# A change to a kernel

A Trainium2 kernel in raw Bass. Each change is traced through the code before it is run; then its result is given, and at the end why.

## The inputs

From the reference program:

~~~python
kernel_name = 'mk_macaron_d1_jaxref_r8_7745a9'
~~~

The reference program's inputs, by name, type and shape:

~~~text
L0_attn_x: float32 [8, 1024, 128]
L0_attn_Wq: float32 [128, 128]
L0_attn_bq: float32 [128]
L0_attn_Wk: float32 [128, 128]
L0_attn_bk: float32 [128]
L0_attn_Wv: float32 [128, 128]
L0_attn_bv: float32 [128]
L0_attn_Wo: float32 [128, 128]
L0_attn_bo: float32 [128]
L0_ffn_wqkv: float32 [2, 128, 1536]
L0_ffn_q_scale: float32 [2, 64]
L0_ffn_k_scale: float32 [2, 64]
L0_ffn_wo: float32 [2, 512, 128]
L0_ffn_ln_g: float32 [2, 128]
L0_ffn_ln_b: float32 [2, 128]
L0_ffn_w1: float32 [2, 128, 682]
L0_ffn_b1: float32 [2, 682]
L0_ffn_w2: float32 [2, 341, 128]
L0_ffn_b2: float32 [2, 128]
~~~

## The kernel

This version passes the check below. Parts that the changes do not touch are left out, as marked.

~~~python
from contextlib import ExitStack
import numpy as np
import concourse.bass as bass
from concourse import mybir
F32 = mybir.dt.float32
BF16 = mybir.dt.bfloat16
ACT = mybir.ActivationFunctionType
ALU = mybir.AluOpType
AX_X = mybir.AxisListType.X
P = 128
HEADS, DH, WIN = 8, 64, 64
INNER = HEADS * DH
HALF = P // 2
DEPTH = 2
LAYERS = 2 * DEPTH
HID = int(P * 4 * 2 / 3)
HID_CHUNKS = [(c, min(P, HID - c)) for c in range(0, HID, P)]
GROUP = 4
GCOLS = GROUP * P
QK_SCALE = 8.0
MASKED = -1e30
HD1 = DH + 1
BANK = 512
KT = WIN + P
VU = P + 3
# ... lines 26 to 33 left out
    cos, sin = np.cos(freqs), np.sin(freqs)
# ... lines 35 to 39 left out
def window_masks():
    i = np.arange(P)[:, None] % WIN
    j = np.arange(P)[None, :]
    open_ = (j >= i) & (j <= i + WIN)
    first = open_ & (j >= WIN)
    return np.stack([np.tile(np.where(m, 0.0, MASKED), (1, 4)) for m in (first, open_)]).astype(np.float32)
class Tile:
    def __init__(self, L, row, n, m):
        self.L, self.row, self.n, self.m = L, row, n, m
class Group:
    def __init__(self, L, row, n, pairs, i):
        self.L, self.row, self.n, self.pairs, self.i = L, row, n, pairs, i
class Query:
    def __init__(self, k, n, m, par):
        self.k, self.n, self.m, self.par = k, n, m, par
def wait(engine, semaphore, value):
    if value > 0:
        engine.wait_ge(semaphore, value)
def before(t, k, times=1):
    return times * (t.n + 1 - k)
def macaron(nc, x_in, wq_in, bq_in, wk_in, bk_in, wv_in, bv_in, wo_att_in, bo_in,
            wqkv_in, qs_in, ks_in, wo_in, lng_in, lnb_in, w1_in, b1_in, w2_in, b2_in,
            rot_in, mask_in, id_in, out):
    B, N, D = x_in.shape
    MT = N // P
    NT = B * MT
    NG = NT // GROUP
    NP = NG // 2
    NC = len(HID_CHUNKS)
# ... lines 69 to 71 left out
    with ExitStack() as ctx:
        sb = lambda n, s, dt=F32: ctx.enter_context(nc.sbuf_tensor(n, s, dt))
        sem = lambda n: ctx.enter_context(nc.semaphore(n))
        X = sb("X", [P, NT, D])
        Y = sb("Y", [P, NT, D])
        ident = sb("ident", [P, P])
        neg_half = sb("neg_half", [P, 16])
        ones_row = sb("ones_row", [1, P])
        psum = ctx.enter_context(nc.psum_tensor("psum", [P, 8 * BANK], F32))
        def bank(i, lo=0, hi=BANK, rows=slice(0, P)):
            return psum[rows, i * BANK + lo:i * BANK + hi]
# ... lines 83 to 91 left out
        qks = sb("qks", [P, 2, DH])
        rot = sb("rot", [P, 4, MT, DH])
        cos = sb("cos", [P, MT, 2, DH])
        sin = sb("sin", [P, MT, 2, DH])
        mask = sb("mask", [P, 2, BANK], BF16)
        windows16 = sb("windows16", [P, P], BF16)
        hT = sb("hT", [P, MT * P + 1])
        sq = sb("sq", [P, 2 * INNER])
        ssq = sb("ssq", [P, 16])
        ssq_floor = sb("ssq_floor", [P, 16])
        rnorm = sb("rnorm", [P, 16])
        qk_cos = sb("qk_cos", [P, 2, 2 * INNER])
        qk_sin = sb("qk_sin", [P, 2, 2 * INNER])
        qkr = sb("qkr", [P, 2 * INNER])
        qT = sb("qT", [P, 2, 4, P])
        kT = sb("kT", [P, 4, 4, KT])
        v = sb("v", [P, 4, HEADS, HD1])
        vprev = sb("vprev", [P, 4, HEADS, HD1])
        neg_max = sb("neg_max", [P, HEADS])
# ... lines 111 to 117 left out
        ln_moments = sb("ln_moments", [P, 8, 2])
        ln_rstd = sb("ln_rstd", [P, 8])
# ... lines 120 to 146 left out
        bo_all = sb("bo_all", [P, P])
        g_out = sb("g_out", [P, 2, P])
        qoff = sb("qoff", [P, 1])
        uoff = sb("uoff", [P, 3])
        shift = sb("shift", [P, 2, MT, 3])
        top = sb("top", [P, 2])
        bias_top = sb("bias_top", [P, 2])
        g_rsum = sb("g_rsum", [P, 2])
        (ident_in, consts_in, consts_done, wa_in, w1_in_sem, w2_in_sem, scales_in, b1_psum, tables_ready,
         w1g_ready, b1_ready, staged_T, hT_ready, qk_psum, v_psum, sq_ready, v_ready, ssq_ready, floor_ready,
         rnorm_ready, rot_ready, sum_ready, qkr_ready, qkT_psum, qT_ready, kT_ready,
         scores_ready, max_ready, probs_ready, probsT_psum, probsT_ready,
         pv_ready, rsum_ready, o_ready, oT_psum, oT_ready, attn_ready, x1_ready,
         stats_ready, var_ready, eps_ready, rstd_ready, z_ready, zT_psum, zT_ready, ag_psum,
         gate_ready, hid_ready, mlp_ready, y_ready, half_ready, zero_row,
         ln_stat, ln_var, ln_eps, ln_root, ln_ready, stored) = map(sem, """ident_in consts_in consts_done wa_in
         w1_in_sem w2_in_sem scales_in b1_psum tables_ready w1g_ready b1_ready staged_T hT_ready qk_psum v_psum
         sq_ready v_ready ssq_ready floor_ready rnorm_ready rot_ready sum_ready qkr_ready
         qkT_psum qT_ready kT_ready scores_ready max_ready probs_ready probsT_psum probsT_ready
         pv_ready rsum_ready o_ready oT_psum oT_ready attn_ready x1_ready stats_ready
         var_ready eps_ready rstd_ready z_ready zT_psum zT_ready ag_psum gate_ready hid_ready
         mlp_ready y_ready half_ready zero_row ln_stat ln_var ln_eps ln_root ln_ready stored""".split())
        (w_in, wt_psum, wt_ready, fold_psum, fold_ready, xT_psum, xT_ready, proj_psum, proj_ready, vo_psum,
         vo_ready, shift_ready, ones_done, g_scores, th_half_ready, th_full_ready, mix_ready, theta_ready,
         top_ready, bias_ready, g_probs_ready, pT_psum, pT_ready, out_psum, g_rsum_ready, g_o, x_ready) = map(
            sem, """w_in wt_psum wt_ready fold_psum fold_ready xT_psum xT_ready proj_psum proj_ready vo_psum
            vo_ready shift_ready ones_done g_scores th_half_ready th_full_ready mix_ready theta_ready
            top_ready bias_ready g_probs_ready pT_psum pT_ready out_psum g_rsum_ready g_o x_ready""".split())
        loaded = [sem(f"loaded{b}") for b in range(B)]
        vprev_ready = [sem(f"vprev_ready{i}") for i in range(4)]
        h_in = [sem(f"h_in{i}") for i in range(3)]
        heads = lambda t: t.rearrange("p (h d) -> p h d", d=DH)
        def tile_at(L, row):
            return Tile(L, row, L * NT + row, row % MT) if 0 <= row < NT else None
        def group_at(L, row):
            return Group(L, row, L * NG + row, L * NP + row // 2, row % 2) if 0 <= row < NG else None
        def query_at(k):
            return Query(k, k // MT, k % MT, k // MT % 2) if 0 <= k < NT else None
        def over(L):
            return L % DEPTH < DEPTH - 1
        def fills(L, g):
            return over(L) and g - NG >= -4
        def program(local_slot, mlp_slot, global_slot):
            for L in range(LAYERS):
                for s in range(-4 if L == 0 else 0, NT + 2):
                    local_slot(L, s)
                for g in range(1, NG):
                    mlp_slot(L, g)
                if L == DEPTH - 1:
                    for k in range(-1, NT + 3):
                        global_slot(k)
        def early_tile(k):
            return k - NT - 3
        PIECES = [[("x", 0)], [("x", 1)], [("p", 0)], [("p", 1)], [("o", 0)], [("o", 1)], [("o", 2)], []]
        FIRST = {NG - 6: [("w", 0)], NG - 5: [("w", 1)], NG - 4: [("x", 0), ("x", 1)], NG - 3: [("p", 0), ("p", 1)],
                 NG - 2: [("o", 0), ("o", 1)], NG - 1: [("o", 2)]}
        VALUES = [range(0, 3), range(3, 6), range(6, MT)]
        def first_pieces(L, g):
            return FIRST.get(g, []) if L == DEPTH - 1 else []
        def next_pieces(k):
            return [(k // MT + 1,) + piece for piece in PIECES[k % MT]] if 0 <= k < NT - MT else []
        def piece_bank(n):
            return 7 if n else 0
        def two_pairs_from(L):
            return NG - 4 if over(L) else NG - 6 if L < LAYERS - 1 else NG
        def pair(L, g, c):
            k = 3 * (g - two_pairs_from(L)) + c
            if k >= 0:
                return ((2, 3), (4, 5))[k % 2], 3 if k < 2 else 2
            if g == 0:
                return ((0, 1), (4, 6), (0, 1))[c], None
            return ((2, 3), (4, 5), (0, 1))[c], 3
        def x_bank(t):
            return 4 if t.row >= 5 else 1 if t.L else 6
        def v_bank(t):
            return 0 if t.L and t.row < 3 else 5
        def qT_bank(t):
            return 1 if t.L and t.row < 2 else 5
        def norm_units(L, s):
            lo = 2 * (s + 4) + 6
            if L % DEPTH:
                return None
            if s < 0:
                return range(lo, lo + 2)
            return range(s + 14, s + 15) if 0 <= s and s + 14 < NT else None
        block = ctx.enter_context(nc.Block())
        @block.sync
        def _(sp):
            def load_rows(b):
                sp.dma_start(X[:, b * MT:(b + 1) * MT, :], x_rows[b]).then_inc(loaded[b], 16)
            def load_scales(L):
                i = L % DEPTH
                wait(sp, tables_ready, 4 * L)
                sp.dma_start(qks[:, 0, :], qs_in[i:i + 1, :].partition_broadcast(P)).then_inc(scales_in, 16)
                sp.dma_start(qks[:, 1, :], ks_in[i:i + 1, :].partition_broadcast(P)).then_inc(scales_in, 16)
            def load_projections(L):
                i = L % DEPTH
                wait(sp, v_psum, NT * L)
                sp.dma_start(wqkv[:], wqkv_in[i]).then_inc(wa_in, 16)
                wait(sp, attn_ready, NT * L)
                sp.dma_start(wo[:], wo_in[i].rearrange("(c p) n -> p c n", p=P)).then_inc(wa_in, 16)
            def load_gates(L):
                i = L % DEPTH
                wait(sp, w1g_ready, L)
                wait(sp, b1_ready, 2 * L)
                sp.dma_start(w1[:], w1_in[i]).then_inc(w1_in_sem, 16)
                for c, (lo, size) in enumerate(HID_CHUNKS):
                    for half in range(2):
                        sp.dma_start(b1[0:size, half, c:c + 1],
                                     b1_in[i:i + 1, half * HID + lo:half * HID + lo + size]
                                     .rearrange("o p -> p o")).then_inc(w1_in_sem, 16)
                sp.dma_start(lng[:], lng_in[i:i + 1, :].rearrange("o p -> p o")).then_inc(w1_in_sem, 16)
                sp.dma_start(lnb[:], lnb_in[i:i + 1, :].rearrange("o p -> p o")).then_inc(w1_in_sem, 16)
            def load_output(L):
                i = L % DEPTH
                wait(sp, mlp_ready, NG * L)
                for c, (lo, size) in enumerate(HID_CHUNKS):
                    sp.dma_start(w2[0:size, c, :], w2_in[i, lo:lo + size, :]).then_inc(w2_in_sem, 16)
                sp.dma_start(w2[size:size + 1, c, :], b2_in[i:i + 1, :]).then_inc(w2_in_sem, 16)
            def load_tokens(L, p):
                pairs = L * NP + p
                if pairs == DEPTH * NP:
                    sp.wait_ge(zero_row, 1)
                wait(sp, z_ready, 2 * GROUP * (pairs - 2))
                wait(sp, x1_ready, L * NT + MT * (p + 1))
                dst, src = h[:, pairs % 3], Y[:, p * MT:(p + 1) * MT, :]
                done = h_in[pairs % 3]
                sp.dma_start(dst[:, :, 0:HALF], src[:, :, 0:HALF]).then_inc(done, 16)
                sp.dma_start(dst[1:P, :, HALF:P], src[0:P - 1, :, HALF:P]).then_inc(done, 16)
                sp.dma_start(dst[0:1, 1:MT, HALF:P], src[P - 1:P, 0:MT - 1, HALF:P]).then_inc(done, 16)
            def load_global():
                sp.wait_ge(pv_ready, NT * DEPTH)
                for i, t in enumerate((wq_in, wk_in, wv_in, wo_att_in)):
                    sp.dma_start(w_att[:, i, :], t).then_inc(w_in, 16)
                for i, t in enumerate((bq_in, bk_in, bv_in)):
                    sp.dma_start(bias[:, i:i + 1], t.rearrange("(p o) -> p o", o=1)).then_inc(w_in, 16)
                sp.dma_start(bo, bo_in.rearrange("(o p) -> o p", o=1)).then_inc(w_in, 16)
            def store(b):
                sp.wait_ge(half_ready, NG + 2 * (b + 1))
                sp.dma_start(out_rows[b], X[:, b * MT:(b + 1) * MT, :]).then_inc(stored, 16)
            def local_slot(L, s):
                if t := tile_at(L, s + 3):
                    wait(sp, v_ready, before(t, 0))
                    sp.dma_start(vprev[WIN:P, t.m % 4], v[0:WIN, t.m % 4]).then_inc(vprev_ready[t.m % 4], 16)
                    lo = v[WIN:P, (t.m - 1) % 4] if t.m else v[0:WIN, 0]
                    sp.dma_start(vprev[0:WIN, t.m % 4], lo).then_inc(vprev_ready[t.m % 4], 16)
                if s == 2:
                    load_output(L)
                if s in (NT - 16, NT - 12, NT - 8):
                    load_tokens(L, (s - NT + 16) // 4)
# ... lines 297 to 309 left out
            def global_slot(k):
                if early_tile(k) >= -4:
                    local_slot(DEPTH, early_tile(k))
            load_rows(0)
            sp.dma_start(ident[:], id_in).then_inc(ident_in, 16)
            sp.dma_start(rot[:], rot_in.rearrange("t (m p) d -> p t m d", p=P)).then_inc(consts_in, 16)
            load_scales(0)
            load_projections(0)
            load_rows(1)
            sp.dma_start(mask32, mask_in.rearrange("t p c -> p t c")).then_inc(consts_in, 16)
            load_gates(0)
            for b in range(2, B):
                load_rows(b)
            sp.wait_ge(consts_done, 3)
            program(local_slot, mlp_slot, global_slot)
            store(B - 1)
            sp.wait_ge(stored, 16 * B)
        @block.gpsimd
        def _(pool):
            def root(t):
                wait(pool, floor_ready, before(t, 0))
                wait(pool, qkr_ready, before(t, 1))
                nc.gpsimd.tensor_tensor(rnorm[:], ssq_floor[:], neg_half[:], ALU.pow).then_inc(rnorm_ready, 1)
            def total(t):
                wait(pool, rot_ready, before(t, 0, 6))
                both = qk_cos[:, t.m % 2, :]
                nc.gpsimd.tensor_tensor(both, both, qk_sin[:, t.m % 2, :], ALU.add).then_inc(sum_ready, 1)
            def deviation(L, p):
                pairs = L * NP + p
                wait(pool, eps_ready, pairs + 1)
                wait(pool, z_ready, 2 * GROUP * (pairs - 1))
                nc.gpsimd.tensor_tensor(rstd[:, pairs % 2, :], var_eps[:, pairs % 2, :], neg_half[:, 0:MT],
                                        ALU.pow).then_inc(rstd_ready, 1)
            def normalise(T, rows):
                n, q = len(rows), T % 8
                pool.wait_ge(ln_var, T + n)
                nc.gpsimd.tensor_scalar(ln_rstd[:, q:q + n], ln_moments[:, q:q + n, 1], 1e-5, None,
                                        ALU.add).then_inc(ln_eps, 1)
                units.append(T)
                pool.wait_ge(ln_eps, len(units))
                nc.gpsimd.tensor_tensor(ln_rstd[:, q:q + n], ln_rstd[:, q:q + n], neg_half[:, 0:n],
                                        ALU.pow).then_inc(ln_root, 1)
                pool.wait_ge(ln_root, len(units))
                for i, row in enumerate(rows):
                    nc.gpsimd.tensor_scalar(Y[:, row, :], X[:, row, :], ln_moments[:, q + i, 0:1],
                                            ln_rstd[:, q + i:q + i + 1], ALU.subtract, ALU.mult).then_inc(ln_ready, 1)
            units = []
            def local_slot(L, s):
                if t := tile_at(L, s + 4):
                    root(t)
                    total(t)
                if rows := norm_units(L, s):
                    normalise(2 * NT * (L // DEPTH) + rows[0], rows)
                if s == NT - 3:
                    deviation(L, 0)
                if s == NT - 1:
                    deviation(L, 1)
            def halves(L, g):
                if L == DEPTH - 1 and (t := group_at(L, g)):
                    normalise(NT + t.row * GROUP, range(t.row * GROUP, (t.row + 1) * GROUP))
            def mlp_slot(L, g):
                if fills(L, g):
                    local_slot(L + 1, g - NG)
                halves(L, g - 2)
                if g % 2 == 1 and (g + 3) // 2 < NP:
                    deviation(L, (g + 3) // 2)
            def global_slot(k):
                if k <= 0:
                    halves(DEPTH - 1, NG - 1 + k)
                if NT - 4 <= k < NT - 1:
                    lo = 2 * (k - NT + 4)
                    normalise(2 * NT + lo, range(lo, lo + 2))
                if early_tile(k) >= -4:
                    local_slot(DEPTH, early_tile(k))
            pool.wait_ge(consts_done, 2)
            for lo in (0, 2, 4):
                normalise(lo, range(lo, lo + 2))
            program(local_slot, mlp_slot, global_slot)
        @block.scalar
        def _(act):
            def exponents(t, i):
                act.wait_ge(max_ready, 2 * t.n + i + 1)
                wait(act, probsT_psum, before(t, 1, 2))
                if t.row == 0 and t.L == DEPTH:
                    act.wait_ge(out_psum, NT)
                for c in range(4 * i, 4 * i + 4):
                    last = nc.scalar.activation(probs[:, c * P:(c + 1) * P], bank(3 + i, (c % 4) * P, (c % 4 + 1) * P),
                                                ACT.Exp, bias=neg_max[:, c:c + 1])
                last.then_inc(probs_ready, 1)
            def squares(t, i):
                act.wait_ge(qk_psum, 2 * t.n + i + 1)
                wait(act, ssq_ready, before(t, 1))
                nc.scalar.activation(sq[:, i * INNER:(i + 1) * INNER], bank(i), ACT.Square).then_inc(sq_ready, 1)
            def tokens(t):
                wait(act, staged_T, before(t, 0))
                wait(act, v_psum, before(t, MT - 1))
                x = x_bank(t)
                nc.scalar.copy(hT[0:HALF, t.m * P:(t.m + 1) * P], bank(x, 0, P, slice(0, HALF))).then_inc(hT_ready, 1)
                nc.scalar.copy(hT[HALF:P, t.m * P + 1:(t.m + 1) * P + 1],
                               bank(x, 0, P, slice(HALF, P))).then_inc(hT_ready, 1)
            def outputs(t):
                wait(act, oT_psum, before(t, 0))
                wait(act, attn_ready, before(t, 1))
                nc.scalar.copy(oT, bank(5)).then_inc(oT_ready, 1)
            def values(t):
                wait(act, v_psum, before(t, 0))
                wait(act, pv_ready, before(t, 4))
                if u := tile_at(t.L, t.row - 3):
                    act.wait_ge(vprev_ready[u.m % 4], 32 * (u.n // 4 + 1))
                nc.scalar.copy(v[:, t.m % 4, :, 0:DH], heads(bank(v_bank(t)))).then_inc(v_ready, 1)
            def weights(t, i):
                cols = slice(i * BANK, (i + 1) * BANK)
                act.wait_ge(probsT_psum, 2 * t.n + i + 1)
                wait(act, pv_ready, before(t, 1))
                nc.scalar.copy(probsT[:, cols], bank(6 + i)).then_inc(probsT_ready, 1)
            def rotated(t):
                wait(act, scores_ready, before(t, 2))
                if t.row == 0 and t.L == DEPTH:
                    act.wait_ge(out_psum, NT)
                act.wait_ge(qkT_psum, 2 * t.n + 1)
                src = bank(0).rearrange("p (c n) -> p c n", n=P)
                nc.scalar.copy(kT[:, (t.m + 1) % 4, :, 0:WIN], src[:, :, WIN:P]).then_inc(kT_ready, 1)
                nc.scalar.copy(kT[:, t.m % 4, :, WIN:KT], src).then_inc(kT_ready, 1)
                act.wait_ge(qkT_psum, 2 * t.n + 2)
                nc.scalar.copy(qT[:, t.m % 2].rearrange("p c n -> p (c n)"), bank(qT_bank(t))).then_inc(qT_ready, 1)
            def normal(t):
                act.wait_ge(zT_psum, t.n + 1)
                wait(act, ag_psum, 3 * t.n)
                nc.scalar.copy(zT, bank(7 if t.row else 0)).then_inc(zT_ready, 1)
            def gated(t, c):
                size = HID_CHUNKS[c][1]
                act.wait_ge(ag_psum, 3 * t.n + c + 1)
                wait(act, hid_ready, 3 * t.n + c - 2)
                if c == 0:
                    act.wait_ge(b1_ready, 2 * t.L + 2)
                nc.scalar.activation(gate[c][0:size, :], bank(pair(t.L, t.row, c)[0][1], rows=slice(0, size)),
                                     ACT.Gelu, bias=b1g[0:size, 1, c:c + 1]).then_inc(gate_ready, 1)
# ... lines 447 to 513 left out
            def global_slot(k):
# ... lines 515 to 536 left out
                if t := query_at(k - 1):
                    wait(act, out_psum, t.k - 1)
                    if t.k == 0:
                        act.wait_ge(mlp_ready, NG * DEPTH)
                    for i in range(2):
                        wait(act, pT_psum, 2 * t.k + i + 1)
# ... lines 543 to 549 left out
        def _(dve):
            def tables(L):
                dve.wait_ge(scales_in, 32 * (L + 1))
                for t in range(2):
                    nc.vector.tensor_tensor(cos[:, :, t, :], rot[:, t], qks[:, t:t + 1, :].to_broadcast([P, MT, DH]),
                                            ALU.mult).then_inc(tables_ready, 1)
                for e in range(2):
                    for t in range(2):
# ... lines 558 to 563 left out
            def gate_weights(L):
                dve.wait_ge(w1_in_sem, 16 * 9 * (L + 1))
                wait(dve, ag_psum, 3 * NG * L)
                nc.vector.tensor_scalar(w1g[:], w1[:], lng[:, 0:1], None, ALU.mult).then_inc(w1g_ready, 1)
            def gate_biases(L):
                dve.wait_ge(b1_psum, L + 1)
                wait(dve, gate_ready, 3 * NG * L)
                pb = bank(7, 0, 6).rearrange("p (h c) -> p h c", h=2)
                nc.vector.tensor_tensor(b1g[:, :, 0:2], b1[:, :, 0:2], pb[:, :, 0:2], ALU.add).then_inc(b1_ready, 1)
                last = HID_CHUNKS[-1][1]
                nc.vector.tensor_tensor(b1g[0:last, :, 2:3], b1[0:last, :, 2:3], pb[0:last, :, 2:3],
                                        ALU.add).then_inc(b1_ready, 1)
            def sin_part(t, i):
                x, y = (a.rearrange("p (h e d) -> p h e d", h=HEADS, e=2)
                        for a in (bank(i), qk_sin[:, t.m % 2, i * INNER:(i + 1) * INNER]))
                for e in range(2):
                    lo = e * (DH // 2)
                    nc.vector.tensor_tensor(
                        y[:, :, e, :], x[:, :, 1 - e, :],
                        sin[:, t.m, i:i + 1, lo:lo + DH // 2].to_broadcast([P, HEADS, DH // 2]),
                        ALU.mult).then_inc(rot_ready, 1)
            def cos_part(t, i):
                nc.vector.tensor_tensor(heads(qk_cos[:, t.m % 2, i * INNER:(i + 1) * INNER]), heads(bank(i)),
                                        cos[:, t.m, i:i + 1, :].to_broadcast([P, HEADS, DH]),
                                        ALU.mult).then_inc(rot_ready, 1)
            def maxima(t):
                for i in range(2):
                    s = bank(3 + i).rearrange("p (h k) -> p h k", k=P)
                    wait(dve, scores_ready, before(t, 0))
                    wait(dve, probs_ready, before(t, 1, 2))
                    nc.vector.tensor_reduce(neg_max[:, 4 * i:4 * i + 4], s, AX_X, ALU.max,
                                            negate=True).then_inc(max_ready, 1)
            def sums(t):
                wait(dve, pv_ready, before(t, 0))
                wait(dve, o_ready, before(t, 1, 2))
                for i, bk in enumerate((7, 2)):
                    pv = bank(bk, 0, 4 * HD1).rearrange("p (h d) -> p h d", d=HD1)
                    nc.vector.reciprocal(rsum[:, 4 * i:4 * i + 4], pv[:, :, DH]).then_inc(rsum_ready, 1)
            def shares(t):
                dve.wait_ge(rsum_ready, 2 * t.n + 2)
                wait(dve, oT_psum, before(t, 1))
                for i, bk in enumerate((7, 2)):
                    pv = bank(bk, 0, 4 * HD1).rearrange("p (h d) -> p h d", d=HD1)
                    nc.vector.tensor_tensor(
                        heads(o)[:, 4 * i:4 * i + 4, :], pv[:, :, 0:DH],
                        rsum[:, 4 * i:4 * i + 4].unsqueeze(2).to_broadcast([P, 4, DH]),
                        ALU.mult).then_inc(o_ready, 1)
            def norms(t):
                wait(dve, rnorm_ready, before(t, 0))
                wait(dve, sum_ready, before(t, 0))
                wait(dve, qkT_psum, before(t, 1, 2))
                nc.vector.tensor_tensor(heads(qkr[:]), heads(qk_cos[:, t.m % 2, :]),
                                        rnorm[:].unsqueeze(2).to_broadcast([P, 16, DH]),
                                        ALU.mult).then_inc(qkr_ready, 1)
            def queries(t):
                dve.wait_ge(sq_ready, 2 * t.n + 1)
                wait(dve, sum_ready, before(t, 2))
                wait(dve, qkr_ready, before(t, 2))
                if t.row == 0:
                    dve.wait_ge(tables_ready, 4 * t.L + 4)
                    if t.L == DEPTH:
                        dve.wait_ge(g_scores, NT)
                sin_part(t, 0)
                cos_part(t, 0)
            def keys(t):
                dve.wait_ge(sq_ready, 2 * t.n + 2)
                cos_part(t, 1)
                wait(dve, floor_ready, before(t, 1))
                nc.vector.tensor_reduce(ssq[:], sq[:].rearrange("p (h d) -> p h d", d=DH), AX_X,
                                        ALU.add).then_inc(ssq_ready, 1)
                sin_part(t, 1)
                wait(dve, ssq_ready, before(t, 0))
                wait(dve, rnorm_ready, before(t, 1))
                nc.vector.tensor_scalar_max(ssq_floor[:], ssq[:], 1e-24).then_inc(floor_ready, 1)
            def add_heads(t):
                wait(dve, attn_ready, before(t, 0))
                nc.vector.tensor_tensor(Y[:, t.row, :], bank(3, 0, P), Y[:, t.row, :], ALU.add).then_inc(x1_ready, 1)
            def statistics(L, p):
                pairs = L * NP + p
                hp, q = h[:, pairs % 3], pairs % 2
                dve.wait_ge(h_in[pairs % 3], 48 * (pairs // 3 + 1))
                for m in range(MT):
                    nc.vector.bn_stats(stats[:, m, :], hp[:, m, :]).then_inc(stats_ready, 1)
                dve.wait_ge(stats_ready, MT * (pairs + 1))
                me, se, mo, so = (stats[:, :, i] for i in (1, 2, 4, 5))
                nc.vector.tensor_scalar(half_even[:], me, 0.5, None, ALU.mult).then_inc(var_ready, 1)
                nc.vector.tensor_tensor(spread[:], se, so, ALU.add).then_inc(var_ready, 1)
                dve.wait_ge(var_ready, 6 * pairs + 2)
                nc.vector.scalar_tensor_tensor(out=mean[:, q], in0=mo, scalar=0.5, in1=half_even[:],
                                               op0=ALU.mult, op1=ALU.add).then_inc(var_ready, 1)
                nc.vector.scalar_tensor_tensor(out=half_diff[:], in0=mo, scalar=-0.5, in1=half_even[:],
                                               op0=ALU.mult, op1=ALU.add).then_inc(var_ready, 1)
                nc.vector.tensor_scalar(spread_eps[:], spread[:], 1.0 / P, 1e-5, ALU.mult, ALU.add).then_inc(var_ready, 1)
                dve.wait_ge(var_ready, 6 * pairs + 5)
                nc.vector.tensor_tensor(half_diff_sq[:], half_diff[:], half_diff[:], ALU.mult).then_inc(var_ready, 1)
                dve.wait_ge(var_ready, 6 * pairs + 6)
                wait(dve, rstd_ready, pairs - 1)
                nc.vector.tensor_tensor(var_eps[:, q], half_diff_sq[:], spread_eps[:], ALU.add).then_inc(eps_ready, 1)
            def centre(t):
                dve.wait_ge(rstd_ready, t.pairs + 1)
                wait(dve, zT_psum, t.n - 1)
                for k in range(GROUP):
                    m = t.i * GROUP + k
                    nc.vector.tensor_scalar(z[:, t.i, k, :], h[:, t.pairs % 3, m, :], mean[:, t.pairs % 2, m:m + 1],
                                            rstd[:, t.pairs % 2, m:m + 1], ALU.subtract, ALU.mult).then_inc(z_ready, 1)
            def product(t, c):
                size = HID_CHUNKS[c][1]
                dve.wait_ge(gate_ready, 3 * t.n + c + 1)
                wait(dve, mlp_ready, t.n - 1)
                nc.vector.scalar_tensor_tensor(
                    out=hid[c][0:size, t.i, :], in0=bank(pair(t.L, t.row, c)[0][0], rows=slice(0, size)),
                    scalar=b1g[0:size, 0, c:c + 1], in1=gate[c][0:size, :],
                    op0=ALU.add, op1=ALU.mult).then_inc(hid_ready, 1)
            def moments(T, rows):
                for i, row in enumerate(rows):
                    wait(dve, ln_var, T + i - 7)
                    nc.vector.bn_stats(ln_stats[:, (T + i) % 8, :], X[:, row, :]).then_inc(ln_stat, 1)
                for i, row in enumerate(rows):
                    dve.wait_ge(ln_stat, T + i + 1)
                    wait(dve, ln_ready, T + i - 7)
                    nc.vector.bn_aggr(ln_moments[:, (T + i) % 8, :], ln_stats[:, (T + i) % 8, :]).then_inc(ln_var, 1)
            def half_done(t):
                done = t.L // DEPTH * NG + t.row
                dve.wait_ge(y_ready, t.n + 1)
                xs, ys = (a[:, t.row * GROUP:(t.row + 1) * GROUP, :].rearrange("p m d -> p (m d)") for a in (X, Y))
                nc.vector.scalar_tensor_tensor(out=xs, in0=ys, scalar=0.5, in1=xs, op0=ALU.mult,
                                               op1=ALU.add).then_inc(half_ready, 1)
                if t.L < LAYERS - 1:
                    dve.wait_ge(half_ready, done + 1)
                    moments(NT + t.row * GROUP, range(t.row * GROUP, (t.row + 1) * GROUP))
            def residual(t):
                dve.wait_ge(mlp_ready, t.n + 1)
                y = Y[:, t.row * GROUP:(t.row + 1) * GROUP, :].rearrange("p m d -> p (m d)")
                nc.vector.tensor_tensor(y, bank(6), y, ALU.add).then_inc(y_ready, 1)
                if t.L % DEPTH == DEPTH - 1:
                    half_done(t)
# ... lines 700 to 804 left out
            def global_slot(k):
# ... lines 806 to 842 left out
                if early_tile(k) >= -4:
                    local_slot(DEPTH, early_tile(k))
            nc.vector.memset(neg_half[:], -0.5).then_inc(consts_done, 1)
            nc.vector.memset(ones_row[:], 1.0).then_inc(consts_done, 1)
            dve.wait_ge(loaded[0], 16)
            for lo in (0, 2, 4):
                moments(lo, range(lo, lo + 2))
            nc.vector.memset(v[:, :, :, DH:HD1], 1.0).then_inc(consts_done, 1)
            nc.vector.memset(hT[HALF:P, 0:1], 0.0).then_inc(consts_done, 1)
            nc.vector.memset(h[0:1, :, 0, HALF:P], 0.0).then_inc(consts_done, 1)
            nc.vector.memset(hid2[:], 1.0).then_inc(consts_done, 1)
            dve.wait_ge(ident_in, 16)
            for w in range(2):
                nc.vector.tensor_tensor(windows16[:, w * WIN:(w + 1) * WIN], ident[:, 0:WIN], ident[:, WIN:P],
                                        ALU.add).then_inc(consts_done, 1)
            dve.wait_ge(consts_in, 32)
            tables(0)
            nc.vector.tensor_copy(mask[:], mask32).then_inc(consts_done, 1)
            program(local_slot, mlp_slot, global_slot)
            residual(group_at(LAYERS - 1, NG - 2))
            residual(group_at(LAYERS - 1, NG - 1))
        @block.tensor
        def _(pe):
            def gate_offsets(L):
                pe.wait_ge(w1_in_sem, 16 * 9 * (L + 1))
                wait(pe, zT_ready, NG * L)
                if L == DEPTH:
                    pe.wait_ge(vo_ready, 3 * B)
                for half in range(2):
                    for c, (lo, size) in enumerate(HID_CHUNKS):
                        col = half * 3 + c
                        last = nc.tensor.matmul(bank(7, col, col + 1, slice(0, size)),
                                                w1[:, half * HID + lo:half * HID + lo + size], lnb[:, 0:1],
                                                start=True, stop=True)
                last.then_inc(b1_psum, 1)
            def gates(t, c):
                banks, lag = pair(t.L, t.row, c)
                lo, size = HID_CHUNKS[c]
                if c == 0:
                    pe.wait_ge(zT_ready, t.n + 1)
                if t.row == 0 and c == 0:
                    pe.wait_ge(w1g_ready, t.L + 1)
                    pe.wait_ge(rot_ready, 6 * NT * (t.L + 1))
                elif t.row == 0 and c == 1:
                    pe.wait_ge(probs_ready, 2 * NT * (t.L + 1))
                    pe.wait_ge(probsT_ready, 2 * NT * (t.L + 1) - 1)
                elif t.row == 0:
                    pe.wait_ge(hid_ready, 3 * t.n + 1)
                else:
                    pe.wait_ge(hid_ready, 3 * t.n + c + 1 - lag)
                if t.row == 1 and c == 0:
                    pe.wait_ge(x1_ready, NT * (t.L + 1))
# ... lines 895 to 899 left out
            def normal_transpose(t):
                pe.wait_ge(z_ready, GROUP * (t.n + 1))
                if t.row == 0:
                    pe.wait_ge(kT_ready, 2 * NT * (t.L + 1))
                elif t.row == 1:
                    pe.wait_ge(o_ready, 2 * NT * (t.L + 1))
                else:
                    pe.wait_ge(zT_ready, t.n)
                for k in range(GROUP):
                    last = nc.tensor.transpose(bank(7 if t.row else 0, k * P, (k + 1) * P), z[:, t.i, k, :], ident[:])
                last.then_inc(zT_psum, 1)
            def combine(t):
# ... lines 912 to 914 left out
                if t.row:
                    pe.wait_ge(y_ready, t.n)
                for k in range(GROUP):
                    for c, (lo, size) in enumerate(HID_CHUNKS):
                        rows = size if c < NC - 1 else size + 1
                        last = nc.tensor.matmul(bank(6, k * P, (k + 1) * P),
                                                hid[c][0:rows, t.i, k * P:(k + 1) * P], w2[0:rows, c, :],
                                                start=(c == 0), stop=(c == NC - 1))
                last.then_inc(mlp_ready, 1)
            def scores(t):
                wait(pe, qT_ready, before(t, 0))
# ... lines 926 to 928 left out
                if t.row and (u := tile_at(t.L, t.row + 4)):
                    wait(pe, hT_ready, before(u, 0, 2))
                if t.row == 0 and t.L == DEPTH:
                    pe.wait_ge(theta_ready, NT)
# ... lines 933 to 952 left out
            def tokens_transpose(t):
                if t.L % DEPTH == 0:
                    pe.wait_ge(ln_ready, 2 * NT * (t.L // DEPTH) + t.row + 1)
                else:
                    pe.wait_ge(y_ready, (t.L - 1) * NG + t.row // GROUP + 1)
                if x_bank(t) == 6:
                    wait(pe, hT_ready, before(t, 1, 2))
                elif x_bank(t) == 4:
                    wait(pe, probs_ready, 2 * (t.n - 4))
                elif u := tile_at(t.L, t.row - 3):
                    wait(pe, qT_ready, before(u, 0))
                elif t.row:
                    wait(pe, rot_ready, before(t, 1, 6))
                elif t.L == DEPTH:
                    pe.wait_ge(theta_ready, NT - 1)
                else:
                    wait(pe, hid_ready, 3 * (t.L * NG - 4))
                nc.tensor.transpose(bank(x_bank(t), 0, P), Y[:, t.row, :], ident[:]).then_inc(staged_T, 1)
            def heads_transpose(t):
                wait(pe, o_ready, before(t, 0, 2))
                if u := tile_at(t.L, t.row + 3):
                    wait(pe, qT_ready, before(u, 0))
                else:
                    wait(pe, oT_ready, before(t, 1))
                for c in range(INNER // P):
                    last = nc.tensor.transpose(bank(5, c * P, (c + 1) * P), o[:, c * P:(c + 1) * P], ident[:])
                last.then_inc(oT_psum, 1)
# ... lines 980 to 990 left out
                    last = nc.tensor.matmul(bank(bk, col, col + HD1, slice(0, WIN)),
                                            probsT[:, at_h:at_h + WIN], vprev[:, t.m % 4, h, :],
                                            start=True, stop=True)
                last.then_inc(pv_ready, 1)
            def project_qk(t, i):
                if t.row == 0 and i == 0:
                    pe.wait_ge(wa_in, 32 * (t.L + 1))
                wait(pe, hT_ready, before(t, 0, 2))
                if i == 1:
                    wait(pe, rot_ready, before(t, 1, 6))
                elif u := tile_at(t.L, t.row - 3):
                    wait(pe, kT_ready, before(u, 0, 2))
                elif t.row == 2 and t.L:
                    wait(pe, v_ready, t.n - 1)
                elif t.row == 0 and t.L == DEPTH:
                    pe.wait_ge(theta_ready, NT - 1)
                else:
                    wait(pe, rot_ready, before(t, 1, 6))
                nc.tensor.matmul(bank(i), hT[:, t.m * P:(t.m + 1) * P], wqkv[:, i * INNER:(i + 1) * INNER],
                                 start=True, stop=True).then_inc(qk_psum, 1)
            def project_v(t):
                if v_bank(t) == 0:
                    wait(pe, rot_ready, 6 * (t.n + 1) + 3)
                elif u := tile_at(t.L, t.row - 5):
                    wait(pe, oT_ready, before(u, 0))
                else:
                    wait(pe, v_ready, before(t, 1))
                    if u := tile_at(t.L, t.row - 2):
                        wait(pe, qT_ready, before(u, 0))
                nc.tensor.matmul(bank(v_bank(t)), hT[:, t.m * P:(t.m + 1) * P], wqkv[:, 2 * INNER:3 * INNER],
                                 start=True, stop=True).then_inc(v_psum, 1)
            def project_out(t):
                wait(pe, oT_ready, before(t, 0))
                if u := tile_at(t.L, t.row + 2):
                    pe.wait_ge(probs_ready, 2 * u.n + 1)
                else:
                    wait(pe, x1_ready, before(t, 1))
                for c in range(INNER // P):
                    last = nc.tensor.matmul(bank(3, 0, P), oT[:, c * P:(c + 1) * P], wo[:, c, :],
                                            start=(c == 0), stop=(c == INNER // P - 1))
                last.then_inc(attn_ready, 1)
            def weights_transpose(t, i):
                pe.wait_ge(probs_ready, 2 * t.n + i + 1)
                wait(pe, probsT_ready, before(t, 1, 2))
                if t.row == 0:
                    if i == 0 and t.L == DEPTH:
                        pe.wait_ge(g_o, NT)
                    elif i == 0 and t.L:
                        wait(pe, y_ready, NG * t.L)
                    elif i == 0:
                        pe.wait_ge(hT_ready, before(tile_at(t.L, 4), 0, 2))
                    else:
                        pe.wait_ge(b1_ready, 2 * t.L + 2)
                elif i == 1:
                    wait(pe, o_ready, before(t, 1, 2))
                for c in range(4 * i, 4 * i + 4):
                    last = nc.tensor.transpose(bank(6 + i, (c % 4) * P, (c % 4 + 1) * P),
                                               probs[:, c * P:(c + 1) * P], ident[:])
                last.then_inc(probsT_psum, 1)
            def keys_transpose(t):
                wait(pe, qkr_ready, before(t, 0))
                if u := tile_at(t.L, t.row + 2):
                    pe.wait_ge(rot_ready, 6 * u.n + 3)
                else:
                    wait(pe, kT_ready, before(t, 1, 2))
                if t.row < 2 and t.L:
                    pe.wait_ge(v_ready, t.n + 2)
                for c in range(4):
                    last = nc.tensor.transpose(bank(0, c * P, (c + 1) * P),
                                               qkr[:, INNER + c * P:INNER + (c + 1) * P], ident[:])
                last.then_inc(qkT_psum, 1)
            def queries_transpose(t):
                if t.row < 2 and t.L:
                    pe.wait_ge(rot_ready, 6 * (t.n + 3))
                elif u := tile_at(t.L, t.row + 1):
                    wait(pe, v_ready, before(u, 0))
                else:
                    wait(pe, oT_ready, before(t, 4))
                for c in range(4):
                    last = nc.tensor.transpose(bank(qT_bank(t), c * P, (c + 1) * P),
                                               qkr[:, c * P:(c + 1) * P], ident[:])
                last.then_inc(qkT_psum, 1)
            def local_slot(L, s):
# ... lines 1074 to 1084 left out
                elif s == 0:
# ... lines 1086 to 1089 left out
                    if L == 0:
                        pe.wait_ge(consts_done, 9)
                    scores(tile(0))
                    project_v(tile(3))
# ... lines 1094 to 1248 left out
_INS = ['L0_attn_x', 'L0_attn_Wq', 'L0_attn_bq', 'L0_attn_Wk', 'L0_attn_bk', 'L0_attn_Wv', 'L0_attn_bv',
        'L0_attn_Wo', 'L0_attn_bo', 'L0_ffn_wqkv', 'L0_ffn_q_scale', 'L0_ffn_k_scale', 'L0_ffn_wo',
        'L0_ffn_ln_g', 'L0_ffn_ln_b', 'L0_ffn_w1', 'L0_ffn_b1', 'L0_ffn_w2', 'L0_ffn_b2']
_TRANSPOSED = ('L0_attn_Wq', 'L0_attn_Wk', 'L0_attn_Wv', 'L0_attn_Wo')
def kernel(**inputs):
# ... lines 1254 to 1257 left out
    def declare(name, a):
        arrays[name] = a
        args.append(nc.dram_tensor(name, a.shape, mybir.dt.from_np(a.dtype), kind="ExternalInput").ap())
# ... lines 1261 to 1267 left out
    args.append(nc.dram_tensor("out_0", shape, F32, kind="ExternalOutput").ap())
# ... lines 1269 to 1272 left out
~~~

## The check

Each version is built for the chip and then run in the instruction-level simulator with its race detector on. The run must end, and the outputs must be finite and agree with the reference within bounds. A version can fail by a data race, a semaphore race, a deadlock, NaN or inf, wrong values, a read of memory that it has not written, or a refusal by the build. The simulator fills memory that was never written with NaN and refuses most reads of bytes that still belong to an earlier tile. The race detector takes semaphore waits and drains, with what follows from them, as order. Queue order serves between TensorE's matmuls and transposes, except in the row-tile case below; on another engine it does not order a compute instruction's write after an earlier compute instruction's read, whatever the distance. It also counts as data races, when nothing orders them, two engines on one PSUM bank and 32-partition quadrant, reads included; two matmuls from different row tiles of one tiling mode into one bank and quadrant; and two Pool instructions in which different Q7 cores both read or both write the same 16 partitions, the cores being counted from each operand's start partition. A wait on an engine's compute instruction covers its earlier compute instructions. Most reads of SBUF or PSUM bytes last written under another tensor's name are refused, padding included.

## Change 1, to the kernel above

~~~diff
--- before.py
+++ after.py
@@ -98,7 +98,6 @@
         hT = sb("hT", [P, MT * P + 1])
         sq = sb("sq", [P, 2 * INNER])
         ssq = sb("ssq", [P, 16])
-        ssq_floor = sb("ssq_floor", [P, 16])
         rnorm = sb("rnorm", [P, 16])
         qk_cos = sb("qk_cos", [P, 2, 2 * INNER])
         qk_sin = sb("qk_sin", [P, 2, 2 * INNER])
@@ -153,19 +152,19 @@
         bias_top = sb("bias_top", [P, 2])
         g_rsum = sb("g_rsum", [P, 2])
         (ident_in, consts_in, consts_done, wa_in, w1_in_sem, w2_in_sem, scales_in, b1_psum, tables_ready,
-         w1g_ready, b1_ready, staged_T, hT_ready, qk_psum, v_psum, sq_ready, v_ready, ssq_ready, floor_ready,
+         w1g_ready, b1_ready, staged_T, hT_ready, qk_psum, v_psum, sq_ready, v_ready, ssq_ready,
          rnorm_ready, rot_ready, sum_ready, qkr_ready, qkT_psum, qT_ready, kT_ready,
          scores_ready, max_ready, probs_ready, probsT_psum, probsT_ready,
          pv_ready, rsum_ready, o_ready, oT_psum, oT_ready, attn_ready, x1_ready,
          stats_ready, var_ready, eps_ready, rstd_ready, z_ready, zT_psum, zT_ready, ag_psum,
          gate_ready, hid_ready, mlp_ready, y_ready, half_ready, zero_row,
-         ln_stat, ln_var, ln_eps, ln_root, ln_ready, stored) = map(sem, """ident_in consts_in consts_done wa_in
+         ln_stat, ln_var, ln_root, ln_ready, stored) = map(sem, """ident_in consts_in consts_done wa_in
          w1_in_sem w2_in_sem scales_in b1_psum tables_ready w1g_ready b1_ready staged_T hT_ready qk_psum v_psum
-         sq_ready v_ready ssq_ready floor_ready rnorm_ready rot_ready sum_ready qkr_ready
+         sq_ready v_ready ssq_ready rnorm_ready rot_ready sum_ready qkr_ready
          qkT_psum qT_ready kT_ready scores_ready max_ready probs_ready probsT_psum probsT_ready
          pv_ready rsum_ready o_ready oT_psum oT_ready attn_ready x1_ready stats_ready
          var_ready eps_ready rstd_ready z_ready zT_psum zT_ready ag_psum gate_ready hid_ready
-         mlp_ready y_ready half_ready zero_row ln_stat ln_var ln_eps ln_root ln_ready stored""".split())
+         mlp_ready y_ready half_ready zero_row ln_stat ln_var ln_root ln_ready stored""".split())
         (w_in, wt_psum, wt_ready, fold_psum, fold_ready, xT_psum, xT_ready, proj_psum, proj_ready, vo_psum,
          vo_ready, shift_ready, ones_done, g_scores, th_half_ready, th_full_ready, mix_ready, theta_ready,
          top_ready, bias_ready, g_probs_ready, pT_psum, pT_ready, out_psum, g_rsum_ready, g_o, x_ready) = map(
@@ -327,11 +326,12 @@
         @block.gpsimd
         def _(pool):
             def root(t):
-                wait(pool, floor_ready, before(t, 0))
+                wait(pool, ssq_ready, before(t, 0))
                 wait(pool, qkr_ready, before(t, 1))
-                nc.gpsimd.tensor_tensor(rnorm[:], ssq_floor[:], neg_half[:], ALU.pow).then_inc(rnorm_ready, 1)
+                nc.gpsimd.scalar_tensor_tensor(out=rnorm[:], in0=ssq[:], scalar=1e-24, in1=neg_half[:],
+                                               op0=ALU.max, op1=ALU.pow).then_inc(rnorm_ready, 1)
             def total(t):
-                wait(pool, rot_ready, before(t, 0, 6))
+                wait(pool, rot_ready, before(t, 0, 4))
                 both = qk_cos[:, t.m % 2, :]
                 nc.gpsimd.tensor_tensor(both, both, qk_sin[:, t.m % 2, :], ALU.add).then_inc(sum_ready, 1)
             def deviation(L, p):
@@ -343,12 +343,9 @@
             def normalise(T, rows):
                 n, q = len(rows), T % 8
                 pool.wait_ge(ln_var, T + n)
-                nc.gpsimd.tensor_scalar(ln_rstd[:, q:q + n], ln_moments[:, q:q + n, 1], 1e-5, None,
-                                        ALU.add).then_inc(ln_eps, 1)
                 units.append(T)
-                pool.wait_ge(ln_eps, len(units))
-                nc.gpsimd.tensor_tensor(ln_rstd[:, q:q + n], ln_rstd[:, q:q + n], neg_half[:, 0:n],
-                                        ALU.pow).then_inc(ln_root, 1)
+                nc.gpsimd.scalar_tensor_tensor(out=ln_rstd[:, q:q + n], in0=ln_moments[:, q:q + n, 1], scalar=1e-5,
+                                               in1=neg_half[:, 0:n], op0=ALU.add, op1=ALU.pow).then_inc(ln_root, 1)
                 pool.wait_ge(ln_root, len(units))
                 for i, row in enumerate(rows):
                     nc.gpsimd.tensor_scalar(Y[:, row, :], X[:, row, :], ln_moments[:, q + i, 0:1],
@@ -576,12 +573,10 @@
             def sin_part(t, i):
                 x, y = (a.rearrange("p (h e d) -> p h e d", h=HEADS, e=2)
                         for a in (bank(i), qk_sin[:, t.m % 2, i * INNER:(i + 1) * INNER]))
-                for e in range(2):
-                    lo = e * (DH // 2)
-                    nc.vector.tensor_tensor(
-                        y[:, :, e, :], x[:, :, 1 - e, :],
-                        sin[:, t.m, i:i + 1, lo:lo + DH // 2].to_broadcast([P, HEADS, DH // 2]),
-                        ALU.mult).then_inc(rot_ready, 1)
+                part = sin[:, t.m, i, :].rearrange("p (e d) -> p e d", e=2)
+                nc.vector.tensor_tensor(y, x[:, :, ::-1, :],
+                                        part.unsqueeze(1).to_broadcast([P, HEADS, 2, DH // 2]),
+                                        ALU.mult).then_inc(rot_ready, 1)
             def cos_part(t, i):
                 nc.vector.tensor_tensor(heads(qk_cos[:, t.m % 2, i * INNER:(i + 1) * INNER]), heads(bank(i)),
                                         cos[:, t.m, i:i + 1, :].to_broadcast([P, HEADS, DH]),
@@ -628,13 +623,10 @@
             def keys(t):
                 dve.wait_ge(sq_ready, 2 * t.n + 2)
                 cos_part(t, 1)
-                wait(dve, floor_ready, before(t, 1))
+                wait(dve, rnorm_ready, before(t, 1))
                 nc.vector.tensor_reduce(ssq[:], sq[:].rearrange("p (h d) -> p h d", d=DH), AX_X,
                                         ALU.add).then_inc(ssq_ready, 1)
                 sin_part(t, 1)
-                wait(dve, ssq_ready, before(t, 0))
-                wait(dve, rnorm_ready, before(t, 1))
-                nc.vector.tensor_scalar_max(ssq_floor[:], ssq[:], 1e-24).then_inc(floor_ready, 1)
             def add_heads(t):
                 wait(dve, attn_ready, before(t, 0))
                 nc.vector.tensor_tensor(Y[:, t.row, :], bank(3, 0, P), Y[:, t.row, :], ALU.add).then_inc(x1_ready, 1)
@@ -882,7 +874,7 @@
                     pe.wait_ge(zT_ready, t.n + 1)
                 if t.row == 0 and c == 0:
                     pe.wait_ge(w1g_ready, t.L + 1)
-                    pe.wait_ge(rot_ready, 6 * NT * (t.L + 1))
+                    pe.wait_ge(rot_ready, 4 * NT * (t.L + 1))
                 elif t.row == 0 and c == 1:
                     pe.wait_ge(probs_ready, 2 * NT * (t.L + 1))
                     pe.wait_ge(probsT_ready, 2 * NT * (t.L + 1) - 1)
@@ -962,7 +954,7 @@
                 elif u := tile_at(t.L, t.row - 3):
                     wait(pe, qT_ready, before(u, 0))
                 elif t.row:
-                    wait(pe, rot_ready, before(t, 1, 6))
+                    wait(pe, rot_ready, before(t, 1, 4))
                 elif t.L == DEPTH:
                     pe.wait_ge(theta_ready, NT - 1)
                 else:
@@ -997,7 +989,7 @@
                     pe.wait_ge(wa_in, 32 * (t.L + 1))
                 wait(pe, hT_ready, before(t, 0, 2))
                 if i == 1:
-                    wait(pe, rot_ready, before(t, 1, 6))
+                    wait(pe, rot_ready, before(t, 1, 4))
                 elif u := tile_at(t.L, t.row - 3):
                     wait(pe, kT_ready, before(u, 0, 2))
                 elif t.row == 2 and t.L:
@@ -1005,12 +997,12 @@
                 elif t.row == 0 and t.L == DEPTH:
                     pe.wait_ge(theta_ready, NT - 1)
                 else:
-                    wait(pe, rot_ready, before(t, 1, 6))
+                    wait(pe, rot_ready, before(t, 1, 4))
                 nc.tensor.matmul(bank(i), hT[:, t.m * P:(t.m + 1) * P], wqkv[:, i * INNER:(i + 1) * INNER],
                                  start=True, stop=True).then_inc(qk_psum, 1)
             def project_v(t):
                 if v_bank(t) == 0:
-                    wait(pe, rot_ready, 6 * (t.n + 1) + 3)
+                    wait(pe, rot_ready, 4 * (t.n + 1) + 2)
                 elif u := tile_at(t.L, t.row - 5):
                     wait(pe, oT_ready, before(u, 0))
                 else:
@@ -1050,7 +1042,7 @@
             def keys_transpose(t):
                 wait(pe, qkr_ready, before(t, 0))
                 if u := tile_at(t.L, t.row + 2):
-                    pe.wait_ge(rot_ready, 6 * u.n + 3)
+                    pe.wait_ge(rot_ready, 4 * u.n + 2)
                 else:
                     wait(pe, kT_ready, before(t, 1, 2))
                 if t.row < 2 and t.L:
@@ -1061,7 +1053,7 @@
                 last.then_inc(qkT_psum, 1)
             def queries_transpose(t):
                 if t.row < 2 and t.L:
-                    pe.wait_ge(rot_ready, 6 * (t.n + 3))
+                    pe.wait_ge(rot_ready, 4 * (t.n + 3))
                 elif u := tile_at(t.L, t.row + 1):
                     wait(pe, v_ready, before(u, 0))
                 else:
~~~

### Trace

1. The diff, in its order.
   - The `ssq_floor` buffer goes, with the semaphores `floor_ready` and `ln_eps`.
   - `root` becomes one Pool `scalar_tensor_tensor` reading `ssq`; it waits on `ssq_ready`.
   - `total` waits for 4 `rot_ready` increments per tile, not 6.
   - `normalise` fuses add and pow into one instruction that reads `ln_moments` and writes `ln_rstd`.
   - `sin_part` becomes one VectorE instruction with `x[:, :, ::-1, :]` and a broadcast `sin`.
   - `keys` waits on `rnorm_ready` before the reduce; the floor instruction goes.
   - The TensorE `rot_ready` waits in `gates`, `tokens_transpose`, `project_qk`, `project_v`, `keys_transpose` and `queries_transpose` are rescaled.

2. Removed names. In the printed lines `floor_ready` was incremented only in `keys` and waited on only in `root` and `keys`; all three are gone. `ln_eps` lived only in `normalise`. Both the variable tuple and the name string lose the same two names in the same positions, so `map(sem, ...)` still unpacks correctly. The change is presented as complete; left-out parts of the VectorE and TensorE blocks cannot be searched.

3. Does `root` compute the same value? Old: max(`ssq`, 1e-24), then pow with `neg_half`. New: `op0=ALU.max` with scalar 1e-24, then `op1=ALU.pow` with `in1=neg_half`. The kernel's own `half_done` shows the form (in0 op0 scalar) op1 in1, so the base is the floored sum and the exponent is -0.5. The shapes are all [P,16]. 1e-24 is a normal fp32 number, and a zero sum gives 1e12, not inf. `neg_half` is written by the first VectorE memset, and Pool waits `consts_done` 2 first.

4. Hazards on `ssq`. Tile 0: `keys` waits `rnorm_ready` 0, which is skipped, reduces and increments `ssq_ready` to 1; `root(0)` waits 1. Tile 1: VectorE waits `rnorm_ready` 1, so Pool's read of tile 0 is complete before the reduce overwrites. Tile n=20: the wait is 20, after `root` of tile 19, which itself waited `ssq_ready` 20. Write-after-write on `ssq` is covered by the same chain. Pool's read is after `ssq_ready` n+1. For `rnorm`, `root(t)` still waits `qkr_ready` n, so `norms` of the previous tile has read it. The reader `norms` waits `rnorm_ready` n+1. `squares` waits `ssq_ready` n before rewriting `sq`, unchanged.

5. Can the earlier `rnorm_ready` wait deadlock? The old `keys(t)` waited for n too, but after `sin_part(t, 1)`. Only the reduce of tile t and that last `sin_part` now sit behind it. `root(t-1)` needs `ssq_ready` n from `keys(t-1)` and `qkr_ready` n-1 from `norms(t-2)`. The latter already had to be reachable, since the old `floor_ready` counting did not supply it and the old wait for n stood in the same function. Before `root(t-1)`, Pool runs `total(t-2)`, needing 4(n-1) of `rot_ready`, all from tiles up to t-2. Its `normalise` and `deviation` calls need `ln_var`, `eps_ready` and `z_ready`. At the layer end, `gates` of row 0 needs every `rot_ready` of the layer, but `deviation(L, 0)` at s = NT-3 comes after `root` of row NT-1 at s = NT-5. No cycle follows from the printed order. The exact order of VectorE's `local_slot` is left out.

6. Counting `rot_ready`. `queries` makes `sin_part` + `cos_part` = 2. `keys` makes `cos_part` + `sin_part` = 2, total 4.
   - `total`: 4(n+1), both halves complete.
   - `keys_transpose` with u = t+2: the old 6u+3 was queries of u finished; the new 4u+2 is the same point.
   - `project_v` in bank 0: 6(n+1)+3 becomes 4(n+1)+2, `queries` of tile n+1 done.
   - `queries_transpose`: 4(n+3), all of tile n+2.
   - `project_qk` and `tokens_transpose`: 4n, all of tile n-1. For n=1 this is 4, the last `sin_part` of tile 0, so bank 1 is free.
   - `gates`: 4·NT·(L+1), the full layer.
   Every printed use is rescaled to the same event. Only VectorE increments the semaphore.

7. Index check of `sin_part`. `y` is (h, e, d) with 8, 2, 32. Old e=0: out columns 0:32 from `x` half 1 times `sin` columns 0:32. New: reversing e gives half 1 for position 0, and `part` e=0 is `sin` 0:32. For e=1: half 0 times `sin` 32:64. They agree. `sin[:, t.m, i, :]` is [P,64]; rearranged [P,2,32], unsqueezed [P,1,2,32], broadcast to [P,8,2,32], matching `x` and `y`.

8. Is that operand legal? The pattern for `x` has free steps 64, -32, 1 with counts 8, 2, 32, starting at column 32 of `bank(i)`. Its elements range over 0 to 511, inside the bank. The Trainium skill's VectorE operand page gives the two-tensor layout three 3-D patterns, and its SBUF page takes partitions from the start address and channel count apart from the step pairs; three free dimensions therefore fit. A negative step is a valid element step, as the SBUF page records a backwards VectorE read. One input only is in PSUM (`sin` is SBUF), output is SBUF. How the builder slices `::-1` is not printed, so some risk remains.

9. Hazards of `sin_part`. It reads the bank after `sq_ready`, so ScalarE is finished there. It writes the same `qk_sin` bytes as before; `queries` waits `sum_ready` n-1 and covers Pool's reading of the buffer two tiles earlier. No new read of its own engine's output appears.

10. `normalise`. First unit T=0, n=2, q=0: `ln_var` 2 gives both moments; the fused write makes `ln_root` 1, and `len(units)` is 1. T=8 with n=1: is slot 0 of `ln_rstd` still being read by the old tensor_scalar? `ln_var` 9 follows `bn_aggr` of index 8, which waited `ln_ready` 1, incremented by that very read. For T=8, n=2 (later units) the wait reaches `ln_ready` 2, covering both slots. A four-wide unit likewise covers four. `ln_moments` is rewritten only after `ln_ready`, whose increment comes after the fused read. The formula is (var + 1e-5)^-0.5, and the [P,n] shapes match with a step of 2 in `in0`.

11. Engine legality of the fused Pool form. All operands are SBUF and fp32, with no PSUM. Pool already executes `ALU.pow` in a tensor_tensor, and a two-op tensor_scalar with `ALU.subtract` and `ALU.mult`. The Trainium skill does not say whether Pool accepts `scalar_tensor_tensor` with pow; nothing printed refuses it. All operands start at partition 0, so each Q7 core keeps its own partitions. SBUF shrinks.

12. Weighing. The semaphore counts map exactly, and hazards on `ssq`, `rnorm` and `ln_rstd` close. The riskiest new access is Pool's direct read of `ssq`, closed by `wait(dve, rnorm_ready, before(t, 1))` before the reduce. Residual doubt lies with the build accepting the reversed slice and the fused Pool instruction. The forecast is a pass.

Verdict before the run: it passes the check (chance of passing: 82 in 100).

### Result

The version was refused by the build.

~~~text
ValueError: I-1106: Engine Pool is invalid for TensorScalarPtr instruction. Must be DVE. A scalar_tensor_tensor runs only on the Vector engine (DVE), and the compiler refuses the program. Use nc.vector.scalar_tensor_tensor
  line 1261, in kernel: macaron(nc, *args)
  line 326, in macaron: @block.gpsimd
  line 383, in _: normalise(lo, range(lo, lo + 2))
  line 347, in normalise: nc.gpsimd.scalar_tensor_tensor(out=ln_rstd[:, q:q + n], in0=ln_moments[:, q:q + n, 1], scalar=1e-5,
~~~

## Trying a fix

The message says that Pool is invalid for a `scalar_tensor_tensor`, which runs only on VectorE. It points at the fused `ln_root` instruction in `normalise`, reached from the first loop `for lo in (0, 2, 4)`, before `program` ever calls `root`. Change 1 put the same form into `root`, so that line would be refused next. A repair has to supply both values with Pool instructions of kinds the kernel already uses: a `tensor_scalar` for the first operation, then a `tensor_tensor` with `ALU.pow`. The second reads what the first wrote, so a wait or an explicit drain must stand between them; here it is a wait: `ln_eps` in `normalise`, `floor_ready` in `root`. Moving the work to VectorE would change which engine each wait has to cover. Flooring into `rnorm` keeps `ssq_floor` and the VectorE floor removed.

~~~diff
--- before.py
+++ after.py
@@ -153,5 +153,5 @@
         g_rsum = sb("g_rsum", [P, 2])
         (ident_in, consts_in, consts_done, wa_in, w1_in_sem, w2_in_sem, scales_in, b1_psum, tables_ready,
-         w1g_ready, b1_ready, staged_T, hT_ready, qk_psum, v_psum, sq_ready, v_ready, ssq_ready,
+         w1g_ready, b1_ready, staged_T, hT_ready, qk_psum, v_psum, sq_ready, v_ready, ssq_ready, floor_ready,
          rnorm_ready, rot_ready, sum_ready, qkr_ready, qkT_psum, qT_ready, kT_ready,
          scores_ready, max_ready, probs_ready, probsT_psum, probsT_ready,
@@ -159,11 +159,11 @@
          stats_ready, var_ready, eps_ready, rstd_ready, z_ready, zT_psum, zT_ready, ag_psum,
          gate_ready, hid_ready, mlp_ready, y_ready, half_ready, zero_row,
-         ln_stat, ln_var, ln_root, ln_ready, stored) = map(sem, """ident_in consts_in consts_done wa_in
+         ln_stat, ln_var, ln_eps, ln_root, ln_ready, stored) = map(sem, """ident_in consts_in consts_done wa_in
          w1_in_sem w2_in_sem scales_in b1_psum tables_ready w1g_ready b1_ready staged_T hT_ready qk_psum v_psum
-         sq_ready v_ready ssq_ready rnorm_ready rot_ready sum_ready qkr_ready
+         sq_ready v_ready ssq_ready floor_ready rnorm_ready rot_ready sum_ready qkr_ready
          qkT_psum qT_ready kT_ready scores_ready max_ready probs_ready probsT_psum probsT_ready
          pv_ready rsum_ready o_ready oT_psum oT_ready attn_ready x1_ready stats_ready
          var_ready eps_ready rstd_ready z_ready zT_psum zT_ready ag_psum gate_ready hid_ready
-         mlp_ready y_ready half_ready zero_row ln_stat ln_var ln_root ln_ready stored""".split())
+         mlp_ready y_ready half_ready zero_row ln_stat ln_var ln_eps ln_root ln_ready stored""".split())
         (w_in, wt_psum, wt_ready, fold_psum, fold_ready, xT_psum, xT_ready, proj_psum, proj_ready, vo_psum,
          vo_ready, shift_ready, ones_done, g_scores, th_half_ready, th_full_ready, mix_ready, theta_ready,
@@ -329,6 +329,7 @@
                 wait(pool, ssq_ready, before(t, 0))
                 wait(pool, qkr_ready, before(t, 1))
-                nc.gpsimd.scalar_tensor_tensor(out=rnorm[:], in0=ssq[:], scalar=1e-24, in1=neg_half[:],
-                                               op0=ALU.max, op1=ALU.pow).then_inc(rnorm_ready, 1)
+                nc.gpsimd.tensor_scalar(rnorm[:], ssq[:], 1e-24, None, ALU.max).then_inc(floor_ready, 1)
+                wait(pool, floor_ready, before(t, 0))
+                nc.gpsimd.tensor_tensor(rnorm[:], rnorm[:], neg_half[:], ALU.pow).then_inc(rnorm_ready, 1)
             def total(t):
                 wait(pool, rot_ready, before(t, 0, 4))
@@ -344,7 +345,10 @@
                 n, q = len(rows), T % 8
                 pool.wait_ge(ln_var, T + n)
+                nc.gpsimd.tensor_scalar(ln_rstd[:, q:q + n], ln_moments[:, q:q + n, 1], 1e-5, None,
+                                        ALU.add).then_inc(ln_eps, 1)
                 units.append(T)
-                nc.gpsimd.scalar_tensor_tensor(out=ln_rstd[:, q:q + n], in0=ln_moments[:, q:q + n, 1], scalar=1e-5,
-                                               in1=neg_half[:, 0:n], op0=ALU.add, op1=ALU.pow).then_inc(ln_root, 1)
+                pool.wait_ge(ln_eps, len(units))
+                nc.gpsimd.tensor_tensor(ln_rstd[:, q:q + n], ln_rstd[:, q:q + n], neg_half[:, 0:n],
+                                        ALU.pow).then_inc(ln_root, 1)
                 pool.wait_ge(ln_root, len(units))
                 for i, row in enumerate(rows):
~~~

No Pool `scalar_tensor_tensor` remains in the printed lines. In `root` the wait for `qkr_ready` n still precedes the first write of `rnorm`, and `floor_ready` n+1 orders the pow after it. VectorE's wait for `rnorm_ready` n covers the read of `ssq`, since the pow follows the floor. `normalise` returns to its earlier form. The main risk is a fault that the refusal hid: the reversed slice in `sin_part`, or a left-out `rot_ready` count. Both weigh less than the cure. Chance of passing: 82 in 100.

The patched version passed the check.

The run confirms that the build accepts both Pool pairs and the reversed slice in `sin_part`, and that the new counts pass the simulated check; no hunk was tested alone, and the patched version was not run on a chip. The patch cures the fault. It gives up both fusions in `root` and `normalise`, but the VectorE floor, `ssq_floor` and the two extra `sin_part` instructions per tile stay removed. No other printed Pool line needs mending. The text before the run says that a repair "has to" use Pool instructions for both values; that is too strict, since the starting kernel floors `ssq` on VectorE and `root` could have gone back to that form.

## Why change 1 failed

The deciding rule is the one the build states: a `scalar_tensor_tensor` belongs to the Vector engine, whatever its operations and operands. No order of events matters. Before the change the rule was kept because every printed `scalar_tensor_tensor` was issued by `nc.vector`, while Pool split add from pow and the floor ran on VectorE.

On a chip. The build refuses this version, so no program exists and nothing reaches a chip.

The trace in hindsight. Step 11 met the deciding question and left it open: "nothing printed refuses it". It argued from Pool's use of `ALU.pow` in `tensor_tensor` and of two operations in `tensor_scalar`. Those show that Pool takes the operations and the simpler forms; they do not show that it takes a scalar and a second tensor in one instruction.

Step 3 used `half_done` to learn the meaning of the operands and did not note that it is issued by `nc.vector`. So are the printed uses in `statistics` and `product`, while the starting kernel's Pool block splits add and pow and pays a wait on `ln_eps` between them. That was a warning, though not proof. Step 12 then put the doubt aside as residual.

Step 10 examined "T=8 with n=1", which does not occur: `norm_units` gives rows 8 and 9 together at s=-3, and the first single-row unit is row 14 at s=0. The two-row case in the same step reaches the right conclusion. The reversed slice doubted in steps 8 and 12 remains in the patched version, which passed.

To carry over. When a change fuses operations into a `scalar_tensor_tensor`, check the engine that the instruction form allows as well as its operations and operands: by the message this form is accepted on the Vector engine only.
